# A change to a kernel

A Trainium2 kernel in raw Bass. Each change is traced through the code before it is run; then its result is given, and at the end why.

## The inputs

From the reference program:

~~~python
kernel_name = 'mk_conv_seq_d1_conv_nhwc512_a6ee92'
_drawn_inputs = setup_inputs
def setup_inputs(seed: int = 0):
    np.random.seed(seed)
    _w = jnp.asarray
    def _rec_inputs():
        import jax
        import jax.numpy as jnp
        _gk = jax.random.key(seed)
        x = 7.22e-05 + 1 * jax.random.normal(jax.random.fold_in(_gk, 1), (16, 32, 32, 512), jnp.float32)
        return x
    x = _rec_inputs()
    def _L0_conv_setup():
        import jax, jax.numpy as jnp
        import numpy as np
        N_HEADS = 8
        D_HEAD = 64
        SCALE = D_HEAD ** (-0.5)
        key = jax.random.key(seed)
        k1, k2, k3 = jax.random.split(key, 3)
        B, H, W, C = (16, 32, 32, 512)
        ft = jax.random.normal(k1, (B, H, W, C), dtype=jnp.float32)
        w_qkv = jax.random.normal(k2, (C, N_HEADS * D_HEAD * 3), dtype=jnp.float32) * C ** (-0.5)
        b_qkv = jnp.zeros((N_HEADS * D_HEAD * 3,), dtype=jnp.float32)
        w_out = jax.random.normal(k3, (N_HEADS * D_HEAD, C), dtype=jnp.float32) * (N_HEADS * D_HEAD) ** (-0.5)
        b_out = jnp.zeros((C,), dtype=jnp.float32)
        return {'ft': ft, 'w_qkv': w_qkv, 'b_qkv': b_qkv, 'w_out': w_out, 'b_out': b_out}
    _L0_conv_all = _L0_conv_setup()
    _L0_conv_in = {k: v for k, v in _L0_conv_all.items() if k in ('w_qkv', 'b_qkv', 'w_out', 'b_out', )}
    del _L0_conv_all
    return {
        "x": x,
        "L0_conv_w_qkv": _L0_conv_in["w_qkv"],
        "L0_conv_b_qkv": _L0_conv_in["b_qkv"],
        "L0_conv_w_out": _L0_conv_in["w_out"],
        "L0_conv_b_out": _L0_conv_in["b_out"],
    }
def setup_inputs(seed=0):
    import zlib
    import numpy as np
    out = dict(_drawn_inputs(seed))
    spreads = {'L0_conv_b_qkv': (0.0, 0.1), 'L0_conv_b_out': (0.0, 0.1)}
    factors = {}
    for name, (base, spread) in spreads.items():
        noise = np.random.default_rng([zlib.crc32(name.encode()), seed]).standard_normal(out[name].shape)
        drawn = base * np.exp(spread * noise) if base else spread * noise
        out[name] = jnp.asarray(drawn.astype(out[name].dtype))
    for name, factor in factors.items():
        out[name] = (out[name] * factor).astype(out[name].dtype)
    return out
~~~

## The kernel

This version passes the check below. Parts that the changes do not touch are left out, as marked.

~~~python
import math
from contextlib import ExitStack
import concourse.bass as bass
from concourse import mybir
P = 128
BATCH, HEIGHT, WIDTH, CH = 16, 32, 32, 512
TOKENS = HEIGHT * WIDTH
HEADS, DIM = 8, 64
SCALE = DIM ** -0.5
PROB_BIAS = 8 * math.log(2)
QKV = 3 * DIM
TOKEN_TILES = TOKENS // P
CH_TILES = CH // P
HALF = 512
HALVES = TOKENS // HALF
Q_TILES = HALF // P
UNITS = HEADS * HALVES
UNIT = 4
STEPS = UNITS * UNIT
KEYS_PER_STEP = 2
X_SLOTS, Y_SLOTS, O_SLOTS, HI_SLOTS, LO_SLOTS = 3, 3, 3, 4, 2
W_PARTS, X_PARTS = 4, HALVES * CH_TILES
V_GROUP = HEADS // 2
V_WIDTH = 2 * DIM + 2
PV_W = DIM + 1
SCORE_BANKS, PV_BANK, RING_BANKS, FILL_BANKS = (0, 1, 2), 6, (4, 5), (3, 7)
SCORE_TILES = STEPS * KEYS_PER_STEP
TERMS = 3 * CH_TILES
FIRST_SLOT, LAST_SLOT, BEGIN_SLOT = -17, STEPS + 39, -8
X_SPLIT_SLOT = (-17, -16, -15, -15, -14, -13, -12, -11)
O_TRANSPOSE_SLOT = (62, 64, 65, 67, 68, 69, 70, 72)
PROJECT_PARTS = (((66, 0, TERMS),), ((67, 0, TERMS),), ((68, 0, TERMS),), ((69, 0, TERMS),), ((71, 0, TERMS),),
                 ((74, 0, 6), (76, 6, TERMS)), ((99, 0, 6), (100, 6, TERMS)), ((103, 0, TERMS),))
V_SLOT = ((-13, -12, -11, -9, -6, -5, -4, -3), (11, 15, 18, 20, 23, 26, 28, 31))
Y_BIAS_SLOT = (54, 56, 58, 67, 69, 71, 73, 76)
FIRST_V_SLOT = (-6, -5, -5, -4, -4, -3, -1, 0)
LAST_O_TRANSPOSE_SLOT = (62, 62, 62, 64, 66, 66, 67, 68)
# ... lines 38 to 43 stand in the diff
        return [(begin + half, 0, TERMS)]
    if half == 1:
        return [(begin, 0, 6), (begin + 1, 6, TERMS)]
    if h == 2:
        return [(begin - 2, 0, TERMS)]
    return [(begin - 3, 0, 4), (begin - 2, 4, TERMS)]
MAX_TILES = (((0,), (1,)), ((2,), (3,)), ((4, 5), (6,)), ((7,), ()))
def v_slot(b, group, t):
    return FIRST_V_SLOT[t] if b == 0 and group == 0 else V_SLOT[group][t]
def project_parts(b, t):
    return ((LAST_PROJECT_SLOT[t], 0, TERMS),) if b == BATCH - 1 else PROJECT_PARTS[t]
def fills_of_slot(b, c):
    parts = []
    for h in range(HEADS):
        for half in range(HALVES):
            parts += [(("qk", h, half), first, last) for at, first, last in qk_parts(b, h, half) if at == c]
# ... lines 60 to 65 stand in the diff
def ring_early(c):
    u, at = divmod(c + 5, UNIT)
    return [("row_max", u, n // 2, n % 2) for n in MAX_TILES[at][0]] if 0 <= u < UNITS else []
def ring_late(c):
    u, at = divmod(c + 5, UNIT)
    if not 0 <= u < UNITS:
        return []
    return [("row_max", u, n // 2, n % 2) for n in MAX_TILES[at][1]] + ([("shift", u)] if at == 3 else [])
def transposes_of_slot(b, c):
    slot = LAST_O_TRANSPOSE_SLOT if b == BATCH - 1 else O_TRANSPOSE_SLOT
    return [("o_transpose", t) for t in range(TOKEN_TILES) if slot[t] == c]
def y_biases_of_slot(b, c):
    slot = LAST_Y_BIAS_SLOT if b == BATCH - 1 else Y_BIAS_SLOT
    return [t for t in range(TOKEN_TILES) if slot[t] == c]
def x_splits_of_slot(c):
    return [n for n in range(X_PARTS) if X_SPLIT_SLOT[n] == c]
CANONICAL = range(FIRST_SLOT, LAST_SLOT + 1)
def rank(w):
    kind = w[0]
    if kind == "row_max":
        return (w[1] * Q_TILES + w[2]) * HALVES + w[3]
    if kind == "qk":
        return w[1] * HALVES + w[2]
    if kind == "v":
# ... lines 90 to 96 stand in the diff
        for c in CANONICAL:
            begun += [((STEPS * b + c, phase, b, n), b, w) for phase, work in enumerate(of_slot(b, c)) for n, w in enumerate(work)]
    return [(b, w) for _, b, w in sorted(begun)]
RING_ORDER = in_order(lambda b, c: (ring_early(c), ring_late(c)))
# ... lines 101 to 107 stand in the diff
    for b, (w, first, last, c) in FILL_PIECES:
        if first == 0:
            banks[b, w] = min(FILL_BANKS, key=lambda k: free[k])
        free[banks[b, w]] = STEPS * b + c + (EMPTIED_AFTER[w[0]] if last == TERMS else STEPS)
    return banks
BANK_OF = banks_in_turn()
def before_in_bank():
    found, latest = {}, {}
    for order in (RING_ORDER, FILL_ORDER):
        for work in order:
            bank = BANK_OF[work]
            if bank in latest:
                found[work] = latest[bank]
            latest[bank] = work
# ... lines 122 to 131 left out
SLOTS = [(g, [b for b in range(BATCH) if FIRST_SLOT <= g - STEPS * b <= LAST_SLOT + 2])
         for g in range(BEGIN_SLOT, STEPS * (BATCH - 1) + max(LAST_PROJECT_SLOT) + 3)]
def is_step(g):
    return 0 <= g < STEPS * BATCH
def attention_block(nc: bass.Bass, x, xT, w_qkv, b_qkv, w_out, b_out, out):
# ... lines 137 to 140 left out
    with ExitStack() as ctx:
        def sb(name, shape, dt):
            return ctx.enter_context(nc.sbuf_tensor(name, shape, dt))
        def sem(name):
            return ctx.enter_context(nc.semaphore(name))
        wqkv_hi = sb("wqkv_hi", [P, CH_TILES, HEADS * QKV], f32r)
        wqkv_lo = sb("wqkv_lo", [P, CH_TILES, HEADS * QKV], f32r)
        wout_hi = sb("wout_hi", [P, CH_TILES, CH], f32r)
        wout_lo = sb("wout_lo", [P, CH_TILES, CH], f32r)
        xT_hi = sb("xT_hi", [P, CH_TILES, TOKENS], f32r)
        xT_lo = sb("xT_lo", [P, CH_TILES, TOKENS], f32r)
        oT_hi = sb("oT_hi", [P, O_SLOTS, CH_TILES, P], f32r)
        oT_lo = sb("oT_lo", [P, O_SLOTS, CH_TILES, P], f32r)
        x_in = sb("x_in", [P, X_SLOTS, HALF], f32)
        o_heads = sb("o_heads", [P, TOKEN_TILES, CH], f32)
        v_parts = sb("v_parts", [P, TOKEN_TILES, HEADS, V_WIDTH], f16)
        k_lo_hi = sb("k_lo_hi", [P, 2, TOKENS], f32r)
        k_shift = sb("k_shift", [P, 2, TOKENS], f32r)
        q_hi_hi = sb("q_hi_hi", [P, 2, TOKENS], f32r)
        q_shift = sb("q_shift", [P, 2, TOKENS], f32r)
        p_full = sb("p_full", [P, 2, KEYS_PER_STEP, HALF], f32)
        p_hi = sb("p_hi", [P, HI_SLOTS, KEYS_PER_STEP, HALF], f16)
        p_lo = sb("p_lo", [P, LO_SLOTS, KEYS_PER_STEP, HALF], f16)
# ... lines 164 to 166 left out
        v_bias = sb("v_bias", [P, CH_TILES], f32)
        out_bias = sb("out_bias", [P, CH], f32)
        max_parts = sb("max_parts", [P, 2, Q_TILES, 2], f32)
        row_max = sb("row_max", [P, 2, Q_TILES], f32)
        prob_bias = sb("prob_bias", [P, 1], f32)
        inv_sum = sb("inv_sum", [P, Q_TILES], f32)
        stage = o_heads
        zeros = oT_hi[:, 1, 0, :].bitcast(f32)
        bias_hi, bias_lo = oT_hi[:, 0, :, :], oT_lo[:, 0, :, :]
        psum = ctx.enter_context(nc.psum_tensor("psum", [P, 8, HALF], f32))
        pv = psum[:, PV_BANK, 0:Q_TILES * PV_W].rearrange("p (t e) -> p t e", e=PV_W)
        def bank(b, w):
# ... lines 179 to 194 stand in the diff
        y_biased = sem("y_biased")
        ready = {kind: sem(f"{kind}_ready") for kind in PER_BATCH}
        hi_done = {kind: sem(f"{kind}_hi_done") for kind in ("qk", "v", "o_transpose")}
        q_hi_done = sem("q_hi_done")
        k_lo_done = sem("k_lo_done")
        x_hi_done = sem("x_hi_done")
        x_lo_done = sem("x_lo_done")
        first_x_lo_done = sem("first_x_lo_done")
        done = {kind: sem(f"{kind}_done") for kind in PER_BATCH}
        max_joined = sem("max_joined")
        k_shift_ready = [sem(f"k_shift_ready{k}") for k in range(HALVES)]
        q_hi_hi_ready = [sem(f"q_hi_hi_ready{k}") for k in range(HALVES)]
        scores_ready = sem("scores_ready")
        exp_done = sem("exp_done")
        p_lo_ready = [sem(f"p_lo_ready{k}") for k in range(2)]
        DVE, POOL = False, True
        pv_done = sem("pv_done")
# ... lines 212 to 217 stand in the diff
        def wait(engine, semaphore, n):
            if n > 0:
                engine.wait_ge(semaphore, n)
        def wait_work(engine, signal, b, w):
            wait(engine, signal[w[0]], b * PER_BATCH[w[0]] + rank(w) + 1)
        def wait_low(engine, g):
            wait(engine, p_lo_ready[on_pool(g)], low_parts(g))
        def weight_part(part, c):
            if part < 3:
                return wqkv_hi[:, c, part * HALF:(part + 1) * HALF], wqkv_lo[:, c, part * HALF:(part + 1) * HALF]
            return wout_hi[:, c, :], wout_lo[:, c, :]
        def stage_slot(part, c):
            return (part * CH_TILES + c) % TOKEN_TILES
        def x_part(n):
            half, c = divmod(n, CH_TILES)
            cols = slice(half * HALF, (half + 1) * HALF)
            return xT_hi[:, c, cols], xT_lo[:, c, cols]
        def x_stage(b, n):
            if b == 0:
                return p_full[:, n // 2, n % 2, :] if n < CH_TILES else (y_tile[:, n - CH_TILES, :] if n < CH_TILES + Y_SLOTS
                                                                         else x_in[:, X_SLOTS - 1, :])
            return x_in[:, x_number(b, n) % X_SLOTS, :]
# ... lines 240 to 243 left out
                return y_tile[:, t % LAST_Y_SLOTS, :]
            return y_tile[:, t % Y_SLOTS, :]
        def x_free(engine, b, n):
            if b > 0:
                wait_work(engine, ready, b - 1, ("qk", HEADS - 1, n // CH_TILES))
        def x_number(b, n):
# ... lines 250 to 256 stand in the diff
        @block.sync
# ... lines 258 to 295 stand in the diff
                sp.dma_start(q_hi_hi[DIM:P, h % 2, cols].bitcast(f32),
                             q_hi_hi[0:DIM, h % 2, cols].bitcast(f32)).then_inc(q_hi_hi_ready[half], 16)
                wait_work(sp, hi_done, b, ("qk", h, half))
                sp.dma_start(k_shift[DIM:P, h % 2, cols].bitcast(f32),
                             k_lo_hi[DIM:P, h % 2, cols].bitcast(f32)).then_inc(k_shift_ready[half], 16)
            def y_load(b, t):
                if b == BATCH - 1 and t >= LAST_Y_SLOTS:
                    wait(sp, y_stored[t - LAST_Y_SLOTS], 16 * (b + 1))
                elif b == BATCH - 1 and t >= Y_SLOTS:
                    wait(sp, x_lo_done, (BATCH - 1) * X_PARTS)
                elif t >= Y_SLOTS:
                    wait(sp, y_stored[t - Y_SLOTS], 16 * (b + 1))
                else:
                    wait(sp, y_stored[max(u for u in range(TOKEN_TILES) if u % Y_SLOTS == t)], 16 * b)
                sp.dma_start(y_place(b, t), x_tok[b, t * P:(t + 1) * P, :]).then_inc(y_loaded[t], 16)
            def y_store(b, t):
                wait_work(sp, done, b, ("project", t))
                sp.dma_start(out_tok[b, t * P:(t + 1) * P, :], y_place(b, t)).then_inc(y_stored[t], 16)
            for g, batches in SLOTS:
                for b in batches:
                    c = g - STEPS * b
# ... lines 317 to 322 stand in the diff
                            x_load(*divmod(ahead, X_PARTS))
                    for t in range(TOKEN_TILES):
                        if ("project", t) in completed_in_slot(b, c):
                            y_store(b, t)
                            if t + Y_SLOTS < TOKEN_TILES and b < BATCH - 1:
                                y_load(b, t + Y_SLOTS)
                            if b == BATCH - 1 and t + LAST_Y_SLOTS < TOKEN_TILES:
                                y_load(b, t + LAST_Y_SLOTS)
                        if t < (LAST_Y_SLOTS if b == BATCH - 1 else Y_SLOTS) and t in y_biases_of_slot(b, c + 3):
                            y_load(b, t)
            for t in range(TOKEN_TILES):
                sp.wait_ge(y_stored[t], 16 * BATCH)
        @block.gpsimd
        def _(pool):
            nc.gpsimd.memset(identity[:, :], 0.0).then_inc(consts_ready, 1)
# ... lines 338 to 343 stand in the diff
                nc.gpsimd.tensor_tensor(lo, x_stage(b, n), hi.bitcast(f32),
                                        ALU.subtract).then_inc(x_lo_done, 1)
            def step_lo(g):
                wait(pool, exp_done, KEYS_PER_STEP * (g + 1))
                wait(pool, pv_done, g + 1 - LO_SLOTS)
                nc.gpsimd.tensor_tensor(p_lo[:, g % LO_SLOTS, :, :], p_full[:, g % 2, :, :],
# ... lines 350 to 356 stand in the diff
            for g, batches in SLOTS:
                if is_step(g) and on_pool(g):
                    step_lo(g)
                for b in batches:
                    if b > 0:
                        for n in x_splits_of_slot(g - STEPS * b):
                            x_lo(b, n)
                    for t in y_biases_of_slot(b, g - STEPS * b):
                        y_bias(b, t)
        @block.tensor
# ... lines 367 to 381 stand in the diff
            def three_terms(a_hi, a_lo, b_hi, b_lo):
                return [pair for c in range(CH_TILES) for pair in
                        ((a_hi(c), b_hi(c)), (a_hi(c), b_lo(c)), (a_lo(c), b_hi(c)))]
            def terms_of(w):
                if w[0] == "qk":
                    toks = slice(w[2] * HALF, (w[2] + 1) * HALF)
                    cols = slice(w[1] * QKV, w[1] * QKV + 2 * DIM)
                    return three_terms(lambda c: wqkv_hi[:, c, cols], lambda c: wqkv_lo[:, c, cols],
                                       lambda c: xT_hi[:, c, toks], lambda c: xT_lo[:, c, toks])
                if w[0] == "v":
                    toks = slice(w[2] * P, (w[2] + 1) * P)
                    heads = slice(w[1] * V_GROUP, (w[1] + 1) * V_GROUP)
                    def v_cols(weights):
# ... lines 395 to 400 stand in the diff
            def weights_for(w):
                last_col = {"qk": w[1] * QKV + 2 * DIM, "v": (w[1] + 1) * V_GROUP * QKV}
                return -(-last_col[w[0]] // HALF) if w[0] in last_col else W_PARTS
# ... lines 404 to 421 stand in the diff
            def transpose(b, w):
                claim(b, w)
                t = w[1]
                wait(pe, o_ready, UNITS * b + UNITS - 1 + t // Q_TILES)
                for c in range(CH_TILES):
                    last = nc.tensor.transpose(bank(b, w)[:, c * P:(c + 1) * P], o_heads[:, t, c * P:(c + 1) * P], identity[:, :])
                last.then_inc(ready[w[0]], 1)
            def row_max_tile(b, w):
                _, u, q_tile, k_half = w
                h, half = divmod(u, HALVES)
                claim(b, w)
                wait(pe, k_lo_done, PER_BATCH["qk"] * b + rank(("qk", h, 1)) + 1)
                wait(pe, q_hi_hi_ready[half], (HEADS * b + h + 1) * 16)
                q0 = half * HALF + q_tile * P
                nc.tensor.matmul(bank(b, w), q_hi_hi[:, h % 2, q0:q0 + P],
                                 k_lo_hi[:, h % 2, k_half * HALF:(k_half + 1) * HALF],
                                 start=True, stop=True).then_inc(ready["row_max"], 1)
            def shift_tile(b, w):
                u = w[1]
                claim(b, w)
                wait(pe, max_joined, UNITS * b + u + 1)
                nc.tensor.transpose(bank(b, w)[0:Q_TILES, 0:P], row_max[:, u % 2, :],
                                    identity[:, :]).then_inc(ready["shift"], 1)
            def ring(b, w):
                if w[0] == "row_max":
                    row_max_tile(b, w)
                else:
                    shift_tile(b, w)
            def step_scores(g):
# ... lines 451 to 456 stand in the diff
                        wait_work(pe, done, b, ("qk", h, 1))
                        for k in range(HALVES):
                            wait(pe, k_shift_ready[k], (HEADS * b + h + 1) * 16)
                cols = slice(half * HALF, (half + 1) * HALF)
                for n in range(KEYS_PER_STEP):
                    wait(pe, exp_done, KEYS_PER_STEP * g + n + 1 - len(SCORE_BANKS))
# ... lines 463 to 465 left out
                    nc.tensor.matmul(scores(g, n), k_shift[:, h % 2, keys], q_shift[:, h % 2, cols],
                                     start=False, stop=True).then_inc(scores_ready, 1)
            def step_pv(g):
                b, s = divmod(g, STEPS)
                u = s // UNIT
                h = u // HALVES
                if s % (V_GROUP * HALVES * UNIT) == 0:
                    wait_work(pe, done, b, ("v", h // V_GROUP, TOKEN_TILES - 1))
                if s % UNIT == 0:
                    wait(pe, o_ready, UNITS * b + u)
                wait(pe, exp_done, KEYS_PER_STEP * (g + 1))
                wait_low(pe, g)
                for n in range(KEYS_PER_STEP):
                    kt = key_tile(s, n)
                    for qt in range(Q_TILES):
                        qs = slice(qt * P, (qt + 1) * P)
                        hi, lo = p_hi[:, g % HI_SLOTS, n, qs], p_lo[:, g % LO_SLOTS, n, qs]
                        nc.tensor.matmul(pv[:, qt, :], hi, v_parts[:, kt, h, DIM:DIM + PV_W],
                                         start=kt == 0 and qt == 0, stop=False, skip_group_check=True)
                        nc.tensor.matmul(pv[:, qt, 0:DIM], hi, v_parts[:, kt, h, 0:DIM],
                                         start=False, stop=False, skip_group_check=True)
                        last = nc.tensor.matmul(pv[:, qt, :], lo, v_parts[:, kt, h, DIM:DIM + PV_W],
                                                start=False, stop=kt == TOKEN_TILES - 1, skip_group_check=True)
                last.then_inc(pv_done, 1)
            for g, batches in SLOTS:
# ... lines 491 to 495 left out
                        transpose(b, w)
                for b in batches:
                    for piece in fills_of_slot(b, g - STEPS * b):
                        fill(b, *piece)
                if is_step(g + 1):
                    step_scores(g + 1)
# ... lines 502 to 509 stand in the diff
        def _(act):
            def x_hi(b, n):
# ... lines 512 to 530 stand in the diff
                nc.scalar.copy(oT_hi[:, w[1] % O_SLOTS, :, :],
                               bank(b, w).rearrange("p (c k) -> p c k", c=CH_TILES)).then_inc(hi_done["o_transpose"], 1)
            def qk_hi(b, w):
                _, h, half = w
                cols = slice(half * HALF, (half + 1) * HALF)
                wait_work(act, ready, b, w)
                wait(act, scores_ready, SCORE_TILES * b + 8 * KEYS_PER_STEP * (h - 1))
                nc.scalar.activation(q_hi_hi[0:DIM, h % 2, cols], bank(b, w)[0:DIM, :], ACT.Identity,
                                     bias=qk_bias[0:DIM, h:h + 1]).then_inc(q_hi_done, 1)
                nc.scalar.activation(k_lo_hi[DIM:P, h % 2, cols], bank(b, w)[DIM:P, :], ACT.Identity,
                                     bias=qk_bias[DIM:P, h:h + 1]).then_inc(hi_done["qk"], 1)
            def v_hi(b, w):
                _, group, t = w
                wait_work(act, ready, b, w)
                heads = slice(group * V_GROUP, (group + 1) * V_GROUP)
                nc.scalar.copy(v_parts[:, t, heads, DIM:2 * DIM],
                               bank(b, w)[:, 0:V_GROUP * DIM].rearrange("p (h d) -> p h d", d=DIM)).then_inc(hi_done["v"], 1)
            def exp_tile(g, n):
                if n == 0:
                    wait_low(act, g - 2)
                    wait(act, pv_done, g + 1 - HI_SLOTS)
                wait(act, scores_ready, KEYS_PER_STEP * g + n + 1)
                nc.scalar.activation(p_full[:, g % 2, n, :], scores(g, n), ACT.Exp, scale=SCALE, bias=prob_bias[:, :])
# ... lines 554 to 564 stand in the diff
                    for w in transposes_of_slot(b, g - STEPS * b):
                        transposed_hi(b, w)
                for b in batches:
# ... lines 568 to 573 stand in the diff
                    for w in completed_in_slot(b, g - STEPS * b):
                        if w[0] == "v":
                            v_hi(b, w)
                for b in batches:
# ... lines 578 to 612 stand in the diff
                nc.vector.tensor_tensor(oT_lo[:, slot, :, :], bank(b, w).rearrange("p (c k) -> p c k", c=CH_TILES),
                                        oT_hi[:, slot, :, :].bitcast(f32), ALU.subtract).then_inc(done["o_transpose"], 1)
            def v_lo(b, w):
                _, group, t = w
                wait_work(dve, hi_done, b, w)
                heads = slice(group * V_GROUP, (group + 1) * V_GROUP)
                nc.vector.tensor_tensor(v_parts[:, t, heads, 0:DIM],
                                        bank(b, w)[:, 0:V_GROUP * DIM].rearrange("p (h d) -> p h d", d=DIM),
                                        v_parts[:, t, heads, DIM:2 * DIM], ALU.subtract).then_inc(done["v"], 1)
            def qk_lo(b, w):
                _, h, half = w
                src = bank(b, w)
                wait_work(dve, hi_done, b, w)
                cols = slice(half * HALF, (half + 1) * HALF)
                nc.vector.scalar_tensor_tensor(k_lo_hi[0:DIM, h % 2, cols], src[DIM:P, :], qk_bias[DIM:P, h:h + 1],
                                               k_lo_hi[DIM:P, h % 2, cols].bitcast(f32), ALU.add,
                                               ALU.subtract).then_inc(k_lo_done, 1)
                nc.vector.scalar_tensor_tensor(q_shift[DIM:P, h % 2, cols], src[0:DIM, :], qk_bias[0:DIM, h:h + 1],
                                               q_hi_hi[0:DIM, h % 2, cols].bitcast(f32), ALU.add,
                                               ALU.subtract).then_inc(done["qk"], 1)
            def project_add(b, w):
                t = w[1]
                wait(dve, y_biased, TOKEN_TILES * b + t + 1)
                wait_work(dve, ready, b, w)
                y = y_place(b, t)
                nc.vector.tensor_tensor(y, bank(b, w), y, ALU.add).then_inc(done["project"], 1)
            def row_max_part(b, w):
                _, u, q_tile, k_half = w
                wait_work(dve, ready, b, w)
                nc.vector.reduce_max(max_parts[:, u % 2, q_tile, k_half:k_half + 1], bank(b, w),
                                     AX.X).then_inc(done["row_max"], 1)
                if (q_tile, k_half) == (Q_TILES - 1, 1):
                    wait_work(dve, done, b, w)
                    nc.vector.tensor_reduce(row_max[:, u % 2, :], max_parts[:, u % 2, :, :], AX.X,
                                            ALU.max).then_inc(max_joined, 1)
            def shift_rows(b, w):
                h, half = divmod(w[1], HALVES)
                wait_work(dve, ready, b, w)
                nc.vector.scalar_tensor_tensor(
                    q_shift[0:Q_TILES, h % 2, half * HALF:(half + 1) * HALF].rearrange("r (t q) -> r t q", q=P),
                    bank(b, w)[0:Q_TILES, 0:P].rearrange("r (o q) -> r o q", o=1).broadcast_to([Q_TILES, Q_TILES, P]), -1.0,
                    identity[0:Q_TILES, 0:Q_TILES].rearrange("r (t o) -> r t o", o=1).broadcast_to([Q_TILES, Q_TILES, P]),
                    ALU.mult, ALU.mult).then_inc(done["shift"], 1)
            def step_lo(g):
                wait(dve, exp_done, KEYS_PER_STEP * (g + 1))
                wait(dve, pv_done, g + 1 - LO_SLOTS)
                nc.vector.tensor_tensor(p_lo[:, g % LO_SLOTS, :, :], p_full[:, g % 2, :, :],
                                        p_hi[:, g % HI_SLOTS, :, :], ALU.subtract).then_inc(p_lo_ready[DVE], 1)
            def unit_output(g):
                b, s = divmod(g, STEPS)
                u = s // UNIT
                h, half = divmod(u, HALVES)
                wait(dve, pv_done, g + 1)
                wait(dve, o_ready, UNITS * b + u)
                if h == 0:
                    wait(dve, ready["o_transpose"], TOKEN_TILES * (b - 1) + Q_TILES * (half + 1))
                nc.vector.reciprocal(inv_sum[:, :].rearrange("p (t o) -> p t o", o=1),
                                     pv[:, :, DIM:PV_W]).then_inc(inv_ready, 1)
                wait(dve, inv_ready, UNITS * b + u + 1)
                nc.vector.tensor_tensor(
                    o_heads[:, half * Q_TILES:(half + 1) * Q_TILES, h * DIM:(h + 1) * DIM], pv[:, :, 0:DIM],
                    inv_sum[:, :].rearrange("p (t o) -> p t o", o=1).broadcast_to([P, Q_TILES, DIM]),
# ... lines 675 to 685 stand in the diff
                if is_step(g - 2) and (g - 2) % UNIT == UNIT - 1:
                    unit_output(g - 2)
                for b in batches:
                    for w in transposes_of_slot(b, g - STEPS * b):
                        transposed_lo(b, w)
                for b in batches:
# ... lines 692 to 697 stand in the diff
                    for w in ring_late(g - STEPS * b):
                        if w[0] == "row_max":
# ... lines 700 to 713 stand in the diff
    import concourse.bacc as bacc
    from concourse.bass_utils import run_bass_kernel_spmd
    nc = bacc.Bacc("TRN2", target_bir_lowering=False, num_devices=1)
    arrays, args = {}, []
    for name in _INPUTS:
        a = np.ascontiguousarray(inputs[name])
        arrays[f"in_{name}"] = a
        args.append(nc.dram_tensor(f"in_{name}", a.shape, mybir.dt.from_np(a.dtype), kind="ExternalInput").ap())
    x_T = np.ascontiguousarray(np.asarray(inputs["x"]).reshape(BATCH, TOKENS, CH).transpose(0, 2, 1))
    arrays["in_xT"] = x_T
    args.insert(1, nc.dram_tensor("in_xT", x_T.shape, mybir.dt.from_np(x_T.dtype), kind="ExternalInput").ap())
    result = nc.dram_tensor("result", (BATCH, HEIGHT, WIDTH, CH), mybir.dt.float32, kind="ExternalOutput").ap()
    attention_block(nc, *args, result)
    done = run_bass_kernel_spmd(nc, [arrays], core_ids=[0])
    return done.results[0]["result"]
~~~

## The check

Each version is built for the chip and then run in the instruction-level simulator with its race detector on. The run must end, and the outputs must be finite and agree with the reference within bounds. A version can fail by a data race, a semaphore race, a deadlock, NaN or inf, wrong values, a read of memory that it has not written, or a refusal by the build. The simulator fills memory that was never written with NaN and refuses most reads of bytes that still belong to an earlier tile. The race detector takes semaphore waits and drains, with what follows from them, as order. Queue order serves between TensorE's matmuls and transposes, except in the row-tile case below; on another engine it does not order a compute instruction's write after an earlier compute instruction's read, whatever the distance. It also counts as data races, when nothing orders them, two engines on one PSUM bank and 32-partition quadrant, reads included; two matmuls from different row tiles of one tiling mode into one bank and quadrant; and two Pool instructions in which different Q7 cores both read or both write the same 16 partitions, the cores being counted from each operand's start partition. A wait on an engine's compute instruction covers its earlier compute instructions. Most reads of SBUF or PSUM bytes last written under another tensor's name are refused, padding included.

## Change 1, to the kernel above

~~~diff
--- before.py
+++ after.py
@@ -38,6 +38,7 @@
 LAST_PROJECT_SLOT = (63, 63, 64, 65, 66, 67, 68, 69)
 LAST_Y_BIAS_SLOT = (54, 55, 56, 57, 58, 59, 67, 68)
 LAST_Y_SLOTS = Y_SLOTS + X_SLOTS
+W_OUT_SLOT, BIAS_SLOT = 1, 10
 def qk_parts(b, h, half):
     begin = 8 * (h - 1)
     if h == 0 and b == 0:
@@ -60,6 +61,8 @@
     for group in range(2):
         parts += [(("v", group, t), 0, TERMS) for t in range(TOKEN_TILES) if v_slot(b, group, t) == c]
     parts += [(("project", t), first, last) for t in range(TOKEN_TILES) for at, first, last in project_parts(b, t) if at == c]
+    if b == 0 and c == BIAS_SLOT:
+        parts.append((("bias", 0), 0, TERMS))
     return parts
 def completed_in_slot(b, c):
     return [w for w, _, last in fills_of_slot(b, c) if last == TERMS]
@@ -90,7 +93,7 @@
         return w[1] * TOKEN_TILES + w[2]
     return w[1]
 PER_BATCH = {"row_max": UNITS * Q_TILES * HALVES, "shift": UNITS, "qk": HEADS * HALVES, "v": 2 * TOKEN_TILES,
-             "o_transpose": TOKEN_TILES, "project": TOKEN_TILES}
+             "o_transpose": TOKEN_TILES, "project": TOKEN_TILES, "bias": 1}
 def in_order(of_slot):
     begun = []
     for b in range(BATCH):
@@ -101,7 +104,7 @@
 FILL_PIECES = in_order(lambda b, c: ([(w, 0, TERMS, c) for w in transposes_of_slot(b, c)],
                                      [(w, first, last, c) for w, first, last in fills_of_slot(b, c)]))
 FILL_ORDER = [(b, w) for b, (w, first, _, _) in FILL_PIECES if first == 0]
-EMPTIED_AFTER = {"qk": 1.7, "v": 1.0, "project": 1.1, "o_transpose": 0.8}
+EMPTIED_AFTER = {"qk": 1.7, "v": 1.0, "project": 1.1, "o_transpose": 0.8, "bias": 1.1}
 def banks_in_turn():
     banks = {work: RING_BANKS[n % len(RING_BANKS)] for n, work in enumerate(RING_ORDER)}
     free = dict.fromkeys(FILL_BANKS, -100.0)
@@ -179,16 +182,14 @@
             return psum[:, BANK_OF[b, w], :]
         def scores(g, n):
             return psum[:, score_bank(KEYS_PER_STEP * g + n), :]
-        weights_in = [sem(f"weights_in{k}") for k in range(W_PARTS)]
+        weights_in = [[sem(f"weights_in{k}_{c}") for c in range(CH_TILES)] for k in range(W_PARTS)]
         consts_in = sem("consts_in")
         w_hi_done = sem("w_hi_done")
         w_lo_done = sem("w_lo_done")
-        bias_product = sem("bias_product")
         bias_split = sem("bias_split")
-        bias_ready = sem("bias_ready")
         consts_ready = sem("consts_ready")
         fixed_ready = sem("fixed_ready")
-        first_x_loaded = [sem(f"first_x_loaded{k}") for k in range(HALVES)]
+        first_x_loaded = [sem(f"first_x_loaded{n}") for n in range(X_PARTS)]
         x_loaded = [sem(f"x_loaded{k}") for k in range(X_SLOTS)]
         y_loaded = [sem(f"y_loaded{t}") for t in range(TOKEN_TILES)]
         y_stored = [sem(f"y_stored{t}") for t in range(TOKEN_TILES)]
@@ -212,6 +213,7 @@
         inv_ready = sem("inv_ready")
         o_ready = sem("o_ready")
         zeroed = sem("zeroed")
+        shift_rows_ready = sem("shift_rows_ready")
         block = ctx.enter_context(nc.Block())
         def key_tile(step, n):
             return KEYS_PER_STEP * (step % UNIT) + n
@@ -250,7 +252,7 @@
             return b * X_PARTS + n
         def x_arrived(engine, b, n):
             if b == 0:
-                engine.wait_ge(first_x_loaded[n // CH_TILES], 16 * CH_TILES)
+                engine.wait_ge(first_x_loaded[n], 16)
             else:
                 slot = x_number(b, n) % X_SLOTS
                 engine.wait_ge(x_loaded[slot], 16 * (x_number(b, n) // X_SLOTS + 1 - (X_PARTS + X_SLOTS - 1 - slot) // X_SLOTS))
@@ -258,38 +260,36 @@
         def _(sp):
             w_view = w_qkv.rearrange("(c p) n -> p c n", p=P)
             wo_view = w_out.rearrange("(c p) n -> p c n", p=P)
-            def weight_loads(part):
-                for c in range(CH_TILES):
-                    slot = stage_slot(part, c)
-                    if part >= 2:
-                        sp.wait_ge(w_lo_done, (part - 2) * CH_TILES + c + 1)
-                    src = w_view[:, c, part * HALF:(part + 1) * HALF] if part < 3 else wo_view[:, c, :]
-                    sp.dma_start(stage[:, slot, :], src).then_inc(weights_in[part], 16)
+            def weight_load(part, c):
+                slot = stage_slot(part, c)
+                if part >= 2:
+                    sp.wait_ge(w_lo_done, (part - 2) * CH_TILES + c + 1)
+                src = w_view[:, c, part * HALF:(part + 1) * HALF] if part < 3 else wo_view[:, c, :]
+                sp.dma_start(stage[:, slot, :], src).then_inc(weights_in[part][c], 16)
             def x_load(b, n):
                 half, c = divmod(n, CH_TILES)
                 src = xT[b, c * P:(c + 1) * P, half * HALF:(half + 1) * HALF]
                 if b == 0:
-                    sp.dma_start(x_stage(b, n), src).then_inc(first_x_loaded[half], 16)
+                    sp.dma_start(x_stage(b, n), src).then_inc(first_x_loaded[n], 16)
                 else:
                     sp.wait_ge(first_x_lo_done, X_PARTS)
                     wait(sp, x_lo_done, x_number(b - 1, n) - X_SLOTS + 1)
                     sp.dma_start(x_stage(b, n), src).then_inc(x_loaded[x_number(b, n) % X_SLOTS], 16)
-            weight_loads(0)
-            for n in range(CH_TILES):
-                x_load(0, n)
-            weight_loads(1)
+            for c in range(CH_TILES):
+                weight_load(0, c)
+                x_load(0, c)
             for n in range(CH_TILES, X_PARTS):
                 x_load(0, n)
+            for c in range(CH_TILES):
+                weight_load(1, c)
             with nc.allow_non_contiguous_dma(reason="biases, once"):
                 sp.dma_start(qk_bias[:, :], b_qkv.rearrange("(h e) -> e h", e=QKV)[0:P, :]).then_inc(consts_in, 16)
                 for parity in range(2):
                     sp.dma_start(v_bias[parity * DIM:(parity + 1) * DIM, :],
                                  b_qkv.rearrange("(c h e) -> h e c", h=2, e=QKV)[parity, 2 * DIM:QKV, :]).then_inc(consts_in, 16)
             sp.dma_start(out_bias[:, :], b_out.rearrange("(o n) -> o n", o=1).broadcast_to([P, CH])).then_inc(consts_in, 16)
-            weight_loads(2)
-            weight_loads(3)
-            for n in range(X_SLOTS):
-                x_load(1, n)
+            for c in range(CH_TILES):
+                weight_load(2, c)
             def copy_hi(b, h, half):
                 cols = slice(half * HALF, (half + 1) * HALF)
                 wait(sp, q_hi_done, PER_BATCH["qk"] * b + rank(("qk", h, half)) + 1)
@@ -317,6 +317,11 @@
                     for w in completed_in_slot(b, c):
                         if w[0] == "qk":
                             copy_hi(b, w[1], w[2])
+                        if b == 0 and w == ("qk", 0, 1):
+                            for k in range(CH_TILES):
+                                weight_load(3, k)
+                            for n in range(X_SLOTS):
+                                x_load(1, n)
                     for n in x_splits_of_slot(c):
                         ahead = x_number(b, n) + X_SLOTS
                         if X_PARTS + X_SLOTS <= ahead < BATCH * X_PARTS:
@@ -338,6 +343,10 @@
             pool.wait_ge(consts_ready, 1)
             nc.gpsimd.affine_select(out=identity[:, :], in_=identity[:, :], compare_op=ALU.not_equal, fill=1.0,
                                     base=0, pattern=[[-1, P]], channel_multiplier=1).then_inc(consts_ready, 1)
+            nc.gpsimd.memset(k_shift[0:DIM, :, :].bitcast(f32), 0.0).then_inc(zeroed, 1)
+            nc.gpsimd.memset(q_shift[0:DIM, :, :].bitcast(f32), 0.0)
+            pool.wait_ge(zeroed, 1)
+            nc.gpsimd.memset(k_shift[0:Q_TILES, :, :].bitcast(f32), 1.0).then_inc(shift_rows_ready, 1)
             def x_lo(b, n):
                 wait(pool, x_hi_done, x_number(b, n) + 1)
                 hi, lo = x_part(n)
@@ -350,7 +359,7 @@
                                         p_hi[:, g % HI_SLOTS, :, :], ALU.subtract).then_inc(p_lo_ready[POOL], 1)
             def y_bias(b, t):
                 if b == 0 and t == 0:
-                    pool.wait_ge(bias_ready, 1)
+                    wait_work(pool, done, 0, ("bias", 0))
                 wait(pool, y_loaded[t], 16 * (b + 1))
                 nc.gpsimd.tensor_tensor(y_place(b, t), y_place(b, t), out_bias[:, :],
                                         ALU.add).then_inc(y_biased, 1)
@@ -367,15 +376,6 @@
         def _(pe):
             pe.wait_ge(consts_ready, 2)
             pe.wait_ge(fixed_ready, 1)
-            def bias_through_w_out():
-                pe.wait_ge(bias_split, CH_TILES)
-                for c in range(CH_TILES):
-                    nc.tensor.matmul(psum[:, PV_BANK, :], bias_hi[:, c, :], wout_hi[:, c, :], start=c == 0, stop=False)
-                    nc.tensor.matmul(psum[:, PV_BANK, :], bias_hi[:, c, :], wout_lo[:, c, :], start=False, stop=False)
-                    last = nc.tensor.matmul(psum[:, PV_BANK, :], bias_lo[:, c, :], wout_hi[:, c, :], start=False,
-                                            stop=c == CH_TILES - 1)
-                last.then_inc(bias_product, 1)
-                pe.wait_ge(bias_ready, 1)
             def claim(b, w):
                 if (b, w) in BEFORE_IN_BANK:
                     wait_work(pe, done, *BEFORE_IN_BANK[b, w])
@@ -395,6 +395,9 @@
                         return lambda c: weights[:, c, :].rearrange("p (h e) -> p h e", e=QKV)[:, heads, 2 * DIM:QKV]
                     return three_terms(lambda c: xT_hi[:, c, toks], lambda c: xT_lo[:, c, toks],
                                        v_cols(wqkv_hi), v_cols(wqkv_lo))
+                if w[0] == "bias":
+                    return three_terms(lambda c: bias_hi[:, c, :], lambda c: bias_lo[:, c, :],
+                                       lambda c: wout_hi[:, c, :], lambda c: wout_lo[:, c, :])
                 slot = w[1] % O_SLOTS
                 return three_terms(lambda c: oT_hi[:, slot, c, :], lambda c: oT_lo[:, slot, c, :],
                                    lambda c: wout_hi[:, c, :], lambda c: wout_lo[:, c, :])
@@ -404,18 +407,23 @@
             def fill(b, w, first, last):
                 if first == 0:
                     claim(b, w)
-                    if b == 0:
+                    if b == 0 and w != ("qk", 0, 0):
                         wait(pe, w_lo_done, CH_TILES * weights_for(w))
-                    if w[0] == "project":
+                    if w[0] == "bias":
+                        pe.wait_ge(bias_split, CH_TILES)
+                    elif w[0] == "project":
                         wait_work(pe, done, b, ("o_transpose", w[1]))
                     else:
                         half = w[2] if w[0] == "qk" else w[2] // Q_TILES
-                        if b == 0:
+                        if b == 0 and w != ("qk", 0, 0):
                             wait(pe, first_x_lo_done, CH_TILES * (half + 1))
-                        else:
+                        elif b > 0:
                             wait(pe, x_lo_done, x_number(b - 1, CH_TILES * (half + 1)))
                 width = V_GROUP * DIM if w[0] == "v" else HALF
                 for n, (stationary, moving) in list(enumerate(terms_of(w)))[first:last]:
+                    if b == 0 and w == ("qk", 0, 0) and n % 3 == 0:
+                        wait(pe, w_lo_done, n // 3 + 1)
+                        wait(pe, first_x_lo_done, n // 3 + 1)
                     matmul = nc.tensor.matmul(bank(b, w)[:, 0:width], stationary, moving, start=n == 0, stop=n == TERMS - 1)
                 if last == TERMS:
                     matmul.then_inc(ready[w[0]], 1)
@@ -451,6 +459,8 @@
                 b, s = divmod(g, STEPS)
                 u = s // UNIT
                 h, half = divmod(u, HALVES)
+                if g == 0:
+                    pe.wait_ge(shift_rows_ready, 1)
                 if s % UNIT == 0:
                     wait_work(pe, done, b, ("shift", u))
                     if half == 0:
@@ -502,8 +512,6 @@
                 for b in batches:
                     for w in ring_late(g - STEPS * b):
                         ring(b, w)
-                if g == -1:
-                    bias_through_w_out()
                 if is_step(g - 1):
                     step_pv(g - 1)
         @block.scalar
@@ -512,19 +520,19 @@
                 x_free(act, b, n)
                 x_arrived(act, b, n)
                 nc.scalar.copy(x_part(n)[0], x_stage(b, n)).then_inc(x_hi_done, 1)
-            def weights_hi(part):
-                act.wait_ge(weights_in[part], 16 * CH_TILES)
-                for c in range(CH_TILES):
-                    nc.scalar.copy(weight_part(part, c)[0], stage[:, stage_slot(part, c), :]).then_inc(w_hi_done, 1)
+            def weight_hi(part, c):
+                act.wait_ge(weights_in[part][c], 16)
+                nc.scalar.copy(weight_part(part, c)[0], stage[:, stage_slot(part, c), :]).then_inc(w_hi_done, 1)
             def value_bias_hi():
                 act.wait_ge(consts_in, 64)
                 act.wait_ge(fixed_ready, 1)
                 for c in range(CH_TILES):
                     nc.scalar.activation(bias_hi[:, c, :], zeros, ACT.Identity, bias=v_bias[:, c:c + 1]).then_inc(w_hi_done, 1)
-            weights_hi(0)
-            for n in range(X_PARTS):
+            for c in range(CH_TILES):
+                weight_hi(0, c)
+                x_hi(0, c)
+            for n in range(CH_TILES, X_PARTS):
                 x_hi(0, n)
-            weights_hi(1)
             act.wait_ge(consts_in, 64)
             def transposed_hi(b, w):
                 wait_work(act, ready, b, w)
@@ -554,11 +562,9 @@
                 nc.scalar.activation(p_hi[:, g % HI_SLOTS, n, :], scores(g, n), ACT.Exp,
                                      scale=SCALE, bias=prob_bias[:, :]).then_inc(exp_done, 1)
             for g, batches in SLOTS:
-                if g == BEGIN_SLOT + 3:
-                    weights_hi(2)
                 if g == BEGIN_SLOT + 4:
-                    weights_hi(3)
-                    value_bias_hi()
+                    for c in range(CH_TILES):
+                        weight_hi(2, c)
                 if is_step(g):
                     exp_tile(g, 0)
                 for b in batches:
@@ -568,6 +574,9 @@
                     for w in completed_in_slot(b, g - 1 - STEPS * b):
                         if w[0] == "qk":
                             qk_hi(b, w)
+                        if b == 0 and w == ("qk", 0, 0):
+                            for c in range(CH_TILES):
+                                weight_hi(1, c)
                 if is_step(g):
                     exp_tile(g, 1)
                 for b in batches:
@@ -578,35 +587,37 @@
                     if b > 0:
                         for n in x_splits_of_slot(g - STEPS * b):
                             x_hi(b, n)
+                if g == W_OUT_SLOT:
+                    for c in range(CH_TILES):
+                        weight_hi(3, c)
+                    value_bias_hi()
         @block.vector
         def _(dve):
-            nc.vector.memset(k_shift[0:DIM, :, :].bitcast(f32), 0.0).then_inc(zeroed, 1)
-            nc.vector.memset(q_shift[0:DIM, :, :].bitcast(f32), 0.0)
             nc.vector.memset(v_parts[:, :, :, 2 * DIM:V_WIDTH], 1.0)
             nc.vector.memset(zeros, 0.0)
-            nc.vector.memset(prob_bias[:, :], PROB_BIAS)
-            dve.wait_ge(zeroed, 1)
-            nc.vector.memset(k_shift[0:Q_TILES, :, :].bitcast(f32), 1.0).then_inc(fixed_ready, 1)
-            def weights_lo(part):
-                for c in range(CH_TILES):
-                    dve.wait_ge(w_hi_done, part * CH_TILES + c + 1)
-                    hi, lo = weight_part(part, c)
-                    nc.vector.tensor_tensor(lo, stage[:, stage_slot(part, c), :], hi.bitcast(f32), ALU.subtract).then_inc(w_lo_done, 1)
+            nc.vector.memset(prob_bias[:, :], PROB_BIAS).then_inc(fixed_ready, 1)
+            def weight_lo(part, c):
+                dve.wait_ge(w_hi_done, part * CH_TILES + c + 1)
+                hi, lo = weight_part(part, c)
+                nc.vector.tensor_tensor(lo, stage[:, stage_slot(part, c), :], hi.bitcast(f32), ALU.subtract).then_inc(w_lo_done, 1)
+            def first_x_lo(n):
+                dve.wait_ge(x_hi_done, n + 1)
+                hi, lo = x_part(n)
+                nc.vector.tensor_tensor(lo, x_stage(0, n), hi.bitcast(f32), ALU.subtract).then_inc(first_x_lo_done, 1)
             def value_bias_lo():
                 for c in range(CH_TILES):
                     dve.wait_ge(w_hi_done, (W_PARTS * CH_TILES) + c + 1)
                     nc.vector.tensor_scalar(bias_lo[:, c, :], bias_hi[:, c, :].bitcast(f32), v_bias[:, c:c + 1], -1.0,
                                             ALU.subtract, ALU.mult).then_inc(bias_split, 1)
-            weights_lo(0)
-            for n in range(X_PARTS):
-                dve.wait_ge(x_hi_done, n + 1)
-                hi, lo = x_part(n)
-                nc.vector.tensor_tensor(lo, x_stage(0, n), hi.bitcast(f32), ALU.subtract).then_inc(first_x_lo_done, 1)
-            weights_lo(1)
+            for c in range(CH_TILES):
+                weight_lo(0, c)
+                first_x_lo(c)
+            for n in range(CH_TILES, X_PARTS):
+                first_x_lo(n)
             dve.wait_ge(consts_in, 64)
-            def bias_of_output():
-                dve.wait_ge(bias_product, 1)
-                nc.vector.tensor_tensor(out_bias[:, :], psum[:, PV_BANK, :], out_bias[:, :], ALU.add).then_inc(bias_ready, 1)
+            def bias_of_output(b, w):
+                wait_work(dve, ready, b, w)
+                nc.vector.tensor_tensor(out_bias[:, :], bank(b, w), out_bias[:, :], ALU.add).then_inc(done["bias"], 1)
             def transposed_lo(b, w):
                 wait_work(dve, hi_done, b, w)
                 slot = w[1] % O_SLOTS
@@ -675,11 +686,9 @@
                     ALU.mult).then_inc(o_ready, 1)
             dve.wait_ge(consts_ready, 2)
             for g, batches in SLOTS:
-                if g == BEGIN_SLOT + 3:
-                    weights_lo(2)
                 if g == BEGIN_SLOT + 4:
-                    weights_lo(3)
-                    value_bias_lo()
+                    for c in range(CH_TILES):
+                        weight_lo(2, c)
                 for b in batches:
                     for w in ring_early(g - STEPS * b):
                         row_max_part(b, w)
@@ -692,6 +701,9 @@
                     for w in completed_in_slot(b, g - 1 - STEPS * b):
                         if w[0] == "qk":
                             qk_lo(b, w)
+                        if b == 0 and w == ("qk", 0, 0):
+                            for c in range(CH_TILES):
+                                weight_lo(1, c)
                 if is_step(g) and not on_pool(g):
                     step_lo(g)
                 for b in batches:
@@ -700,14 +712,18 @@
                             row_max_part(b, w)
                         else:
                             shift_rows(b, w)
-                if g == -1:
-                    bias_of_output()
+                if g == W_OUT_SLOT:
+                    for c in range(CH_TILES):
+                        weight_lo(3, c)
+                    value_bias_lo()
                 for b in batches:
                     for w in completed_in_slot(b, g - STEPS * b):
                         if w[0] == "v":
                             v_lo(b, w)
                         elif w[0] == "project":
                             project_add(b, w)
+                        elif w[0] == "bias":
+                            bias_of_output(b, w)
 _INPUTS = ["x", "L0_conv_w_qkv", "L0_conv_b_qkv", "L0_conv_w_out", "L0_conv_b_out"]
 def kernel(**inputs):
     import numpy as np
~~~

### Trace

1. Hunks in order.
- Constants: `W_OUT_SLOT, BIAS_SLOT = 1, 10`.
- `fills_of_slot`, `PER_BATCH`, `EMPTIED_AFTER`: a work kind `("bias", 0)`, batch 0, slot 10, in a fill bank (3 or 7).
- Semaphores: `weights_in` becomes 4×4, `first_x_loaded` 8; `bias_product` and `bias_ready` go; `shift_rows_ready` is new.
- SP: weight and x loads interleave; part 3 and `x_load(1, 0..2)` move to the slot where `("qk", 0, 1)` completes.
- Pool: takes over memsets of `k_shift[0:DIM]`, `q_shift[0:DIM]` and the ones in `k_shift[0:4]`; `y_bias` waits for `done["bias"]`.
- PE: `bias_through_w_out` removed; `("qk",0,0)` waits per term; `step_scores(0)` waits for `shift_rows_ready`.
- ACT and DVE: weight part 1 moves to after qk (0,0), part 2 to slot -4, part 3 and the value bias to slot 1; DVE loses the shift memsets; `bias_of_output` reads the fill bank.

2. Weight counters. DVE and ACT both do part 0 in the prologue. `qk_parts(0,0,half)` gives slots -8 and -7, so `completed_in_slot(b, g-1)` finds `("qk",0,0)` at g = -7: part 1. Part 2 comes at g = BEGIN_SLOT+4 = -4 and part 3 at g = 1. Increments are 1..4, 5..8, 9..12, 13..16 on both `w_hi_done` and `w_lo_done`; value bias waits 17..20. The thresholds `part * CH_TILES + c + 1` match.

3. Could the start deadlock? SP loads part 0 and x, then part 1 into stage slots 4..7, with no wait. Part 2 waits for `w_lo_done` 1..4, which the DVE prologue gives. PE at slot -8 needs `w_lo_done` and `first_x_lo_done` n//3+1, at most 4 each; both come from that prologue. `("qk",0,1)` at -7 needs weights_for = ceil(128/512) = 1, so 4, and x count 8. V group 0 (last column 768) needs 8, given at DVE slot -7, and its first slot is -6. V group 1 (column 1536) needs 12, given at -4, and starts at slot 11. Part 3 loads wait for 5..8, after SP has handled `copy_hi` for slot -7, whose `qk_hi` and `qk_lo` come at DVE/ACT slot -6. No cycle appears.

4. Are staging slots reused too early? Part 3 uses `(12 + c) % 8` = 4..7, last read for part 1; the waits 5..8 cover that. `unit_output` of unit 0 runs at g = 5 and writes `o_heads` tiles 0..3, which DVE itself read for part 2 at g = -4. Queue order does not serve there, but PE waits `done["shift"]` for unit 0, incremented by DVE at g = -2 after those reads, before scores; then exp, then `pv_done`, which `unit_output` awaits. Unit 1 writes tiles 4..7 at g = 9; its chain runs through shift unit 1 at g = 2, later than the part 3 reads at g = 1. Closed by `wait(dve, pv_done, g + 1)`.

5. Bias fill. `terms_of` returns 12 pairs, and `fill` waits `w_lo_done` 4·4 = 16 and `bias_split` 4. DVE provides both at g = 1, before slot 10. `claim` uses the computed bank history; the next user of that bank waits `done["bias"]`, raised by `bias_of_output` after reading the bank. `out_bias` is loaded behind `consts_in` 64, awaited by DVE. Pool reads it from slot 54 after `done["bias"]` ≥ 1. `bias_hi` and `zeros` lie in `oT_hi` slots 0 and 1, overwritten by `transposed_hi` from slot 62 after a wait on a later PE instruction. Clean.

6. The moved memsets. `zeros`, `v_parts` ones and `prob_bias` stay on DVE and `fixed_ready` is raised by the last of them. ACT's value bias waits for it. PE too. On Pool, `k_shift[0:DIM]` raises `zeroed`, and `pool.wait_ge(zeroed, 1)` precedes the ones in `k_shift[0:Q_TILES]`: ordered. An f32 memset into SBUF is ordinary Pool work.

7. Who else writes `k_shift` and `q_shift`? `k_shift[DIM:P]` is written by SP DMA and `q_shift[DIM:P]` by `qk_lo`: other partitions, disjoint. But `shift_rows` on DVE writes `q_shift[0:Q_TILES, h % 2, half * HALF:...]`, rows 0..3, which lie inside Pool's `memset(q_shift[0:DIM, :, :])`. Formerly both writes were on DVE. Are they ordered now?

8. When is the first one? `ring_late(c)` has `divmod(c + 5, 4)` = (0, 3) at c = -2, so `("shift", 0)` runs at g = -2: q_shift[0:4, 0, 0:512]. The DVE instruction waits only `wait_work(dve, ready, b, w)`, i.e. `ready["shift"]` ≥ 1 from PE. PE's `shift_tile` waits for its bank claim and `max_joined` 1, both satisfied by DVE.

9. Does any path lead back to Pool? Pool's signals are:
- `consts_ready`: DVE and PE wait 2, but the second increment is on `affine_select`, issued before the memsets.
- `zeroed`: awaited only by Pool, and raised by the `k_shift` memset, before `q_shift`'s.
- `shift_rows_ready`: awaited only in `step_scores` under `if g == 0`. That is called as `step_scores(g + 1)` at slot -1, after PE's shift tile of slot -2. The score matmul comes too late to order the DVE write that it itself awaits through `done["shift"]`.
- `x_lo_done`: raised only for b > 0; batch 0 uses DVE's `first_x_lo`. The first batch-1 split is at slot 64-17 = 47.
- `p_lo_ready[POOL]`: only for steps g ≥ 0. `y_biased`: from slot 54.
None precedes slot -2 on DVE, and the DMAs, ACT's copies and `max_joined` carry no Pool dependency beyond `consts_ready` 2.

10. Could a left-out line close it? PE's loop head is partly left out, but those lines are unchanged and `shift_rows_ready` did not exist before; every other Pool semaphore is too early or too late. So the writes of unit 0 to rows 0..3, columns 0..511, and Pool's zeroing are unordered. In real time Pool probably finishes well before, as weights must load first, so values would likely be right; the race detector nevertheless works from waits. The Trainium skill's "Trainium Architecture — The Big Picture" states that engines run in parallel and synchronise only through semaphores.

11. Remaining units: shift unit 1 at g = 2 follows PE's wait of slot -1 through `ready["shift"]`, so it is ordered. The first unit alone is exposed. The score matmuls' reads of both tensors are ordered by `shift_rows_ready`, whose Pool instruction comes after the `q_shift` memset.

12. Weighing: counters, staging, bias fill and deadlock checks close. One fault remains, and it exists on every schedule: Pool's `memset(q_shift[0:DIM])` against DVE's `shift_rows` for unit 0. The forecast is a data race reported on `q_shift`.

Verdict before the run: it fails with a data race (chance of passing: 4 in 100).

### Result

The version failed with a data race.

~~~text
RaceCondition: Single-core race (core 0)
WRITE(q_shift) without proper synchronization with prior op WRITE(q_shift) which is Pool instruction #9, but this WRITE is only synchronized with Pool instructions through #7.
Prior Instruction I-1994 :  PL Memset out=[dt.float32@q_shift_set:[[2048, 64], [1, 2048]]] mode=Const constant=0 
Current Instruction I-67713 : DVE TensorScalarPtr wait:S[shift_ready]>=1 out=[dt.float32r@q_shift_set:[[2048, 4], [1, 512]]] in=[dt.float32@psum_set+2048:[[4096, 4], [0, 4], [1, 128]], -1, dt.float32@identity_set:[[128, 4], [1, 4], [0, 128]]] op0=AluOpType.mult reverse0=False op1=AluOpType.mult reverse1=False apply_transpose=False is_tensor_scalar_addr=False is_scalar_tensor_tensor=True is_tensor_tensor_scan=False negate_second_output=False  update:S[shift_done]++1
~~~

## Trying a fix

Step 8 of the trace found this fault. The prior WRITE, Pool instruction #9, is `memset(q_shift[0:DIM])`; the current one is DVE's `shift_rows` on 4 rows and 512 columns. It waits only for `shift_ready` at 1, which carries Pool only through #7. DVE must wait for `shift_rows_ready`.

~~~diff
--- before.py
+++ after.py
@@ -659,4 +659,6 @@
             def shift_rows(b, w):
                 h, half = divmod(w[1], HALVES)
+                if b == 0 and w[1] == 0:
+                    dve.wait_ge(shift_rows_ready, 1)
                 wait_work(dve, ready, b, w)
                 nc.vector.scalar_tensor_tensor(
~~~

`shift_rows_ready` rises on the Pool memset after the one of `q_shift`, so the wait covers both, and every later `shift_rows` follows it on DVE. Pool reaches that increment after needing only `consts_ready` and its own `zeroed`, so no cycle forms, and the count never exceeds 1. A second race in the moved staging or bias work could still show; `prob_bias` seems covered through PE's `fixed_ready` and `scores_ready`. Chance of passing: 91 in 100.

The patched version passed the check.

The patched version passed the check; it was not run on a chip. The run confirms that the first `shift_rows` of batch 0 was the access left unordered, and it showed no second fault in the moved staging or bias work. The patch cures the fault with one wait at that access, and the moved memsets stay on Pool. At that point Vector now waits until Pool has finished the `q_shift` memset and the `k_shift` ones after it.

## Why change 1 failed

The race detector takes semaphore waits, with what follows from them, as order; the Trainium skill's page "Trainium Architecture — The Big Picture" likewise says engines synchronise only through semaphores. Before the change both writes stood on Vector, and its wait on `zeroed` and the `k_shift` ones led into `fixed_ready`, which PE awaited before any work. On a chip a late memset would erase the shift rows; weight and x loads probably leave Pool ample time.

The trace in hindsight. The trace's forecast was right. Steps 7 to 9 decided it: the overlap on rows 0..3, the first write at slot -2, and the list of Pool semaphores, none of which carried the memset to Vector in time. One false detail, in step 1: "waits per term"; the code waits where `n % 3 == 0`, so at n = 0, 3, 6 and 9 of the 12 terms, and step 3 uses the right threshold. Step 10 allows for left-out lines and guesses at timing; the message settles the first doubt, and the guess stays not run. The patched version adds one wait, leaves the rest of what steps 2 to 6 examined unchanged and passed the check, so what those steps conclude about counters, staging and deadlock holds in the simulator.

To carry over. When an initialising memset moves to another engine, list every later writer of any of those bytes as well as the readers, and check that each one's first access is ordered after the memset on its new engine, by its own wait or through the waits of other engines.
